# A change to a kernel

A Trainium2 kernel in raw Bass. Each change is traced through the code before it is run; then its result is given, and at the end why.

## The inputs

From the reference program:

~~~python
kernel_name = 'mk_rec_standalone_d1_rec_r8_ede5ce'
_drawn_inputs = setup_inputs
def setup_inputs(seed: int=0):
    np.random.seed(seed)
    _w = jnp.asarray
    def _rec_inputs():
        import jax
        import jax.numpy as jnp
        _rk = jax.random.key(seed)
        r_mask = jax.random.randint(jax.random.fold_in(_rk, 1), (512, 200), 0, 2, jnp.int32)
        return r_mask
    r_mask = _rec_inputs()
    def _L0_rec_setup():
        import jax, jax.numpy as jnp
        import numpy as np
        B, S, D = (512, 200, 64)
        POS_DIM = 2
        H1, H2 = (80, 40)
        NEG_INF = -1000000000.0
        key = jax.random.key(seed)
        ks = jax.random.split(key, 12)
        scale = lambda fan_in: 1.0 / np.sqrt(fan_in)
        return {'sequence_emb': jax.random.normal(ks[0], (B, S, D), dtype=jnp.float32), 'target_emb': jax.random.normal(ks[1], (B, D), dtype=jnp.float32), 'mask': jax.random.randint(ks[2], (B, S), 0, 2, dtype=jnp.int32), 'pos_emb': jax.random.normal(ks[3], (S, POS_DIM), dtype=jnp.float32) * 0.02, 'proj_w': jax.random.normal(ks[4], (D + POS_DIM, D), dtype=jnp.float32) * scale(D + POS_DIM), 'proj_b': jnp.zeros((D,), dtype=jnp.float32), 'w1': jax.random.normal(ks[5], (4 * D, H1), dtype=jnp.float32) * scale(4 * D), 'b1': jnp.zeros((H1,), dtype=jnp.float32), 'w2': jax.random.normal(ks[6], (H1, H2), dtype=jnp.float32) * scale(H1), 'b2': jnp.zeros((H2,), dtype=jnp.float32), 'w3': jax.random.normal(ks[7], (H2, 1), dtype=jnp.float32) * scale(H2), 'b3': jnp.zeros((1,), dtype=jnp.float32)}
    _L0_rec_all = _L0_rec_setup()
    _L0_rec_in = {k: v for k, v in _L0_rec_all.items() if k in ('sequence_emb', 'target_emb', 'pos_emb', 'proj_w', 'proj_b', 'w1', 'b1', 'w2', 'b2', 'w3', 'b3')}
    del _L0_rec_all
    return {'r_mask': r_mask, 'L0_rec_sequence_emb': _L0_rec_in['sequence_emb'], 'L0_rec_target_emb': _L0_rec_in['target_emb'], 'L0_rec_pos_emb': _L0_rec_in['pos_emb'], 'L0_rec_proj_w': _L0_rec_in['proj_w'], 'L0_rec_proj_b': _L0_rec_in['proj_b'], 'L0_rec_w1': _L0_rec_in['w1'], 'L0_rec_b1': _L0_rec_in['b1'], 'L0_rec_w2': _L0_rec_in['w2'], 'L0_rec_b2': _L0_rec_in['b2'], 'L0_rec_w3': _L0_rec_in['w3'], 'L0_rec_b3': _L0_rec_in['b3']}
def setup_inputs(seed=0):
    import zlib
    import numpy as np
    out = dict(_drawn_inputs(seed))
    spreads = {'L0_rec_proj_b': (0.0, 2.0), 'L0_rec_b1': (0.0, 2.0), 'L0_rec_b2': (0.0, 2.0)}
    factors = {'L0_rec_pos_emb': 64.0}
    for name, (base, spread) in spreads.items():
        noise = np.random.default_rng([zlib.crc32(name.encode()), seed]).standard_normal(out[name].shape)
        drawn = base * np.exp(spread * noise) if base else spread * noise
        out[name] = jnp.asarray(drawn.astype(out[name].dtype))
    for name, factor in factors.items():
        out[name] = (out[name] * factor).astype(out[name].dtype)
    return out
~~~

## The kernel

This version passes the check below. Lines that stand in the diff are not repeated here, as marked.

~~~python
import concourse.bass as bass
from concourse import mybir
from contextlib import ExitStack
def din_attention_program(nc, r_mask, seq, target, pos_emb, proj_w, proj_b, w1, b1, w2, b2, w3, b3, out):
    fp32 = mybir.dt.float32
    i32 = mybir.dt.int32
    ALU = mybir.AluOpType
    ACT = mybir.ActivationFunctionType
    AX = mybir.AxisListType
    B, S, D = seq.shape
    H1, H2 = w2.shape
    POS = pos_emb.shape[1]
    P = 128
    Q = B // P
    NP = S // 2
    NQ = S // 4
# ... lines 17 to 57 stand in the diff
            return ctx.enter_context(nc.psum_tensor(name, [P, n], fp32))
# ... lines 59 to 64 stand in the diff
        proj_t2 = sb("proj_t2", [D, 2, D])
        proj_p2 = sb("proj_p2", [POS, 2, D])
        proj_b2 = sb("proj_b2", [P, 1])
        w1_sb = sb("w1_sb", [P, 4, H1])
        w1a, w1b, w1c, w1d = (w1_sb[:, n, :] for n in range(4))
# ... lines 70 to 105 stand in the diff
        E = [sb(f"E{r}", [P, Q, BLK + 1]) for r in range(2)]
        mix = sb("mix", [P, Q, BLK, D + 1])
# ... lines 108 to 119 stand in the diff
        s_small = sem("first_biases_loaded")
        s_w2 = sem("w2_loaded")
        s_late = sem("w3_and_biases_loaded")
        s_mask = sem("mask_loaded")
        s_zero = sem("columns_cleared")
        s_set = sem("gpsimd_setup")
# ... lines 126 to 133 stand in the diff
        s_za = sem("targets_added_first_units")
        s_zb = sem("targets_added_last_units")
        s_ha = sem("hidden1_first_units_done")
        s_hb = sem("hidden1_last_units_done")
        s_l2 = sem("layer2_done")
        s_g = sem("hidden2_done")
        s_l3 = sem("layer3_done")
        s_rows = sem("rows_copied")
        s_st = sem("scores_transposed")
        s_fill = sem("scores_preset")
        s_soft = sem("softmax_step")
        s_exp = sem("exp_done")
        s_mix = sem("block_read")
        s_tree = sem("sum_step")
        s_sum = sem("block_summed")
# ... lines 149 to 185 stand in the diff
            sp.wait_ge(s_fin, 2)
            sp.dma_start(out_v, result[:, :, :]).then_inc(s_out, 16)
            sp.wait_ge(s_out, 16)
        @block.scalar
        def _(act):
# ... lines 191 to 250 stand in the diff
            pe.wait_ge(s_set, 2)
            for q in range(Q):
                last = nc.tensor.transpose(pA[0:D, q * P:(q + 1) * P], tgt_sb[:, q, :], ident[:, :])
            last.then_inc(s_pset, 1)
            pe.wait_ge(s_proj, 16 * N_PROJ)
# ... lines 256 to 393 stand in the diff
            steps = 1
            for c in range(NBLK):
# ... lines 396 to 401 stand in the diff
                    pool.wait_ge(s_sum, c)
                if c + 2 < NBLK:
                    nc.gpsimd.memset(masked[c % 2][:, :, 1:BLK + 1], NEG_INF).then_inc(s_fill, 1)
                nc.gpsimd.tensor_tensor(mix[:, :, 0:n, 0:D], seq_sb[c % RING][:, :, 0:n, :],
                                        e[:, :, 1:n + 1].unsqueeze(3).to_broadcast([P, Q, n, D]), ALU.mult)\
                  .then_inc(s_mix, 1)
                nc.gpsimd.tensor_copy(mix[:, :, 0:n, D], e[:, :, 1:n + 1]).then_inc(s_tree, 1)
                nc.gpsimd.tensor_tensor(acc[:, :, :], acc[:, :, :], e[:, :, 0:1].to_broadcast([P, Q, D + 1]), ALU.mult)\
                  .then_inc(s_tree, 1)
                steps += 2
                pool.wait_ge(s_mix, c + 1)
                while n > 1:
                    n //= 2
                    pool.wait_ge(s_tree, steps)
                    nc.gpsimd.tensor_tensor(mix[:, :, 0:n, :], mix[:, :, 0:n, :], mix[:, :, n:2 * n, :], ALU.add)\
                      .then_inc(s_tree, 1)
                    steps += 1
                pool.wait_ge(s_tree, steps)
                nc.gpsimd.tensor_tensor(acc[:, :, :], acc[:, :, :], mix[:, :, 0, :], ALU.add).then_inc(s_sum, 1)
# ... lines 421 to 444 stand in the diff
                half = slice(h * D, (h + 1) * D)
                nc.vector.tensor_tensor(wB[half, 0, h, :], w1_sb[half, 1, HALF:H1], w1_sb[half, 2, HALF:H1],
                                        ALU.subtract)
                nc.vector.tensor_copy(wB[half, 1, h, :], w1_sb[half, 3, HALF:H1])
# ... lines 449 to 491 stand in the diff
                    dve.wait_ge(s_mask, 16)
                nc.vector.copy_predicated(
                    masked[c % 2][:, :, 1:n + 1].rearrange("p q (j x) -> p q j x", j=NT),
                    mask_i[:, :, c * BLK:c * BLK + n].rearrange("p q (j x) -> p q j x", j=NT),
                    scores).then_inc(s_soft, 1)
                dve.wait_ge(s_soft, SOFT * c + 1)
                nc.vector.tensor_reduce(new_max, masked[c % 2][:, :, 0:n + 1], AX.X, ALU.max).then_inc(s_soft, 1)
                dve.wait_ge(s_soft, SOFT * c + 2)
                if c >= 2:
                    dve.wait_ge(s_exp, c - 1)
# ... lines 502 to 534 stand in the diff
            nc.vector.tensor_tensor(result[:, :, :], acc[:, :, 0:D], inv[:, :, :].to_broadcast([P, Q, D]), ALU.mult)\
              .then_inc(s_fin, 1)
_INS = ['r_mask', 'L0_rec_sequence_emb', 'L0_rec_target_emb', 'L0_rec_pos_emb', 'L0_rec_proj_w', 'L0_rec_proj_b',
        'L0_rec_w1', 'L0_rec_b1', 'L0_rec_w2', 'L0_rec_b2', 'L0_rec_w3', 'L0_rec_b3']
def kernel(**inputs):
    import numpy as _np
    import concourse.bacc as _bacc
    from concourse import mybir as _mybir
    from concourse.bass_utils import run_bass_kernel_spmd as _run
    nc = _bacc.Bacc("TRN2", target_bir_lowering=False, num_devices=1)
    arrays, args = {}, []
    for name in _INS:
        a = _np.ascontiguousarray(inputs[name])
        arrays[f"in_{name}"] = a
        args.append(nc.dram_tensor(f"in_{name}", a.shape, _mybir.dt.from_np(a.dtype), kind="ExternalInput").ap())
    b, _, d = inputs['L0_rec_sequence_emb'].shape
    out = nc.dram_tensor("out_dram", (b, d), _mybir.dt.float32, kind="ExternalOutput").ap()
    din_attention_program(nc, *args, out)
    r = _run(nc, [arrays], core_ids=[0])
    return r.results[0]["out_dram"]
~~~

## The check

Each version is built for the chip and then run in the instruction-level simulator with its race detector on. The run must end, and the outputs must be finite and agree with the reference within bounds. A version can fail by a data race, a semaphore race, a deadlock, NaN or inf, wrong values, a read of memory that it has not written, or a refusal by the build. The simulator fills memory that was never written with NaN and refuses most reads of bytes that still belong to an earlier tile.

## Change 1, to the kernel above

~~~diff
--- before.py
+++ after.py
@@ -17,41 +17,34 @@
     NGRP = S // 8
     BLK = 16
     NBLK = -(-S // BLK)
-    PPB = BLK // 2
     TILE = 32
     NT = P // TILE
-    PPT = PPB // NT
+    PPT = BLK // 2 // NT
+    SQ = B // TILE
     HALF = 64
     HB = H1 - HALF
     NEG_INF = -1000000000.0
     LOWEST = -3.0e38
-    NX, NZA, NZB, NG, RING = 8, 4, 2, 2, 4
-    FIRST = 4
-    L1_LAG, HID_LAG = 1, 1
-    L1B_LAG, ZB_LAG, HB_LAG, L2_LAG, G_LAG = 1, 2, 2, 2, 3
-    L3_LAG, ROWS_LAG, ST_LAG, SOFT_LAG, EXP_LAG = 3, 4, 4, 4, 4
-    END = NQ + 4
+    NX, NZA, NZB, NG, RING, SQRING = 8, 4, 2, 12, 2, 4
     def steps_of(c):
         return min(BLK, S - c * BLK)
     def pairs_of(c):
         return steps_of(c) // 2
     def last_pair(c):
         return (c * BLK + steps_of(c)) // 2 - 1
-    def group_ending(u):
-        return u // 2 if 0 <= u < NQ and u % 2 == 1 else None
     def block_of_last_group(g):
         c = g * 8 // BLK
         return c if 0 <= g < NGRP and 4 * g + 3 == last_pair(c) else None
-    def block_ending(u):
-        g = group_ending(u)
-        return None if g is None else block_of_last_group(g)
-    seq_v = seq.rearrange("(p q) s d -> p q s d", q=Q)
-    mask_v = r_mask.rearrange("(p q) s -> p q s", q=Q)
-    tgt_v = target.rearrange("(p q) d -> p q d", q=Q)
-    out_v = out.rearrange("(p q) d -> p q d", q=Q)
+    L2_LAG, L3_LAG, ST_LAG = 1, 2, 3
+    END = NGRP + ST_LAG
+    seq_v = seq.rearrange("(q p) s d -> p q s d", p=P)
+    seq_sq = seq.rearrange("(r k) (m i) (h d) -> i h r k m d", r=TILE, i=2, h=2)
+    mask_v = r_mask.rearrange("(q p) s -> p q s", p=P)
+    tgt_v = target.rearrange("(q p) d -> p q d", p=P)
+    out_v = out.rearrange("(q p) d -> p q d", p=P)
     ctx = ExitStack()
     with ctx:
-        ctx.enter_context(nc.allow_non_contiguous_dma(reason="a few small vectors and the transposed position table"))
+        ctx.enter_context(nc.allow_non_contiguous_dma(reason="squares of 32 features, small vectors, the position table"))
         def sb(name, shape, dt=fp32):
             return ctx.enter_context(nc.sbuf_tensor(name, shape, dt))
         def ps(name, n=512):
@@ -59,6 +52,7 @@
         def sem(name):
             return ctx.enter_context(nc.semaphore(name))
         seq_sb = [sb(f"seq_sb{r}", [P, Q, BLK, D]) for r in range(RING)]
+        squares = [sb(f"squares{r}", [P, SQ, 4, TILE]) for r in range(SQRING)]
         mask_i = sb("mask_i", [P, Q, S], i32)
         tgt_sb = sb("tgt_sb", [P, Q, D])
         pos_t = sb("pos_t", [POS, S])
@@ -70,36 +64,38 @@
         b1_a = sb("b1_a", [1, 2, HALF])
         b1_b = sb("b1_b", [1, 8, HB])
         w2_raw = sb("w2_raw", [H1, H2])
+        w2_two = sb("w2_two", [P, H2])
         b2_2 = sb("b2_2", [P, 1])
         w3_2 = sb("w3_2", [P, 1])
         b3_sb = sb("b3_sb", [P, 1])
         ident = sb("ident", [P, P])
         ones = sb("ones", [P, 1])
-        ones_row = sb("ones_row", [1, 512])
+        first_act = sb("first_act", [P, 1])
         w_seq = sb("w_seq", [P, H1])
         wB = sb("wB", [P, 3, 2, HB])
-        w_tgtA = sb("w_tgtA", [D, 2, HALF])
-        w_tgtB = sb("w_tgtB", [D, 8, HB])
+        w_tgt2 = sb("w_tgt2", [P, P])
         tgt_t = sb("tgt_t", [D, 512])
         T2 = sb("T2", [P, 512])
         P_t = sb("P_t", [D, S])
         P_pair = sb("P_pair", [P, NP])
         UA = sb("UA", [P, 512])
         UB = sb("UB", [P, 512])
+        b1_2 = sb("b1_2", [P, 2])
         VA = sb("VA", [P, S])
         VB = sb("VB", [P, NGRP])
         w2s = sb("w2s", [H1, 2, HALF])
-        w2AB = sb("w2AB", [P, 3, HALF])
-        w2A = w2AB[:, 0, :]
-        w2B = w2AB[:, 1:3, :].rearrange("k a m -> k (a m)")
+        w2A = sb("w2A", [P, HALF])
+        w2B = sb("w2B", [P, 2, HALF])
+        repeat = sb("repeat", [H1, 8, HB])
+        parity = sb("parity", [P, 2, 1])
         w3s = sb("w3s", [P, PPT, TILE])
         bias2 = sb("bias2", [P, 1])
         bias3 = sb("bias3", [P, 1])
-        X1 = [sb(f"X1_{r}", [P, 512]) for r in range(NX)]
+        X1 = [sb(f"X1_{r}", [P, 4, 512]) for r in range(NX // 4)]
         X2 = [sb(f"X2_{r}", [P, 512]) for r in range(NX)]
         HidA = [sb(f"HidA{r}", [P, 2, 512]) for r in range(NZA)]
         HidB = [sb(f"HidB{r}", [P, 512]) for r in range(NZB)]
-        G = [[sb(f"G{r}_{m}", [P, 512]) for m in range(PPB)] for r in range(NG)]
+        G = [sb(f"G{r}", [P, 512]) for r in range(NG)]
         rows = sb("rows", [P, 512])
         masked = [sb(f"masked{r}", [P, Q, BLK + 1]) for r in range(2)]
         shifted = [sb(f"shifted{r}", [P, Q, BLK + 1]) for r in range(2)]
@@ -108,12 +104,13 @@
         acc = sb("acc", [P, Q, D + 1])
         inv = sb("inv", [P, Q, 1])
         result = sb("result", [P, Q, D])
-        pTr = [ps(f"pTr{i}") for i in range(2)]
         pA = ps("pA", 1024)
+        pL3, pST = pA[:, 0:512], pA[:, 512:1024]
+        pB = ps("pB")
+        pT = ps("pT")
         pL2 = [ps(f"pL2{i}") for i in range(4)]
-        pB, pL3, pST = pL2[0], pL2[1], pL2[2]
         s_seq = [sem(f"seq_loaded{r}") for r in range(RING)]
-        s_seq0 = sem("first_steps_loaded")
+        s_sq = [sem(f"squares_loaded{r}") for r in range(SQRING)]
         s_tgt = sem("target_loaded")
         s_proj = sem("projection_loaded")
         s_w1 = sem("w1_loaded")
@@ -126,8 +123,7 @@
         s_pset = sem("tensor_setup")
         s_vset = sem("vector_setup")
         s_aset = sem("scalar_setup")
-        s_tr = sem("pair_transposed")
-        s_x1 = sem("pair_copied")
+        s_x1 = sem("quad_transposed")
         s_x2 = sem("products_written")
         s_l1a = sem("layer1_first_units_done")
         s_l1b = sem("layer1_last_units_done")
@@ -149,37 +145,46 @@
         s_fin = sem("final_step")
         s_out = sem("output_stored")
         SOFT = 4
-        TGT_T, P_SET, W_SET, V_SET, W2_SET, W3_SET, UA_SET, UB_SET, BIAS_SET = range(1, 10)
-        TGT_TR, P_MM, T_MM, V_MM, UA_MM, UB_MM, SUM2_MM, SUM3_MM = range(1, 9)
-        N_PROJ, N_W1, N_SMALL, N_LATE = 3, 2, 2, 15
+        TGT_T, P_SET, W_SET, B1_SET, V_SET, W2_SET, W3_SET, U_SET, BIAS_SET = range(1, 10)
+        TGT_TR, P_MM, T_MM, B1_MM, V_MM, U_MM, W2_MM, SUM_MM = range(1, 9)
+        N_PROJ, N_W1, N_SMALL, N_W2, N_LATE = 3, 2, 4, 3, 5
         block = ctx.enter_context(nc.Block())
+        def load_squares(queue, g, j):
+            i, h = divmod(j, 2)
+            queue.dma_start(squares[g % SQRING][j * TILE:(j + 1) * TILE, :, :, :],
+                            seq_sq[i, h, :, :, 4 * g:4 * g + 4, :]).then_inc(s_sq[g % SQRING], 16)
         @block.sync
         def _(sp):
             sp.dma_start(tgt_sb[:, :, :], tgt_v).then_inc(s_tgt, 16)
             sp.dma_start(proj_t2[:, :, :], proj_w[0:D, :].unsqueeze(1).to_broadcast([D, 2, D])).then_inc(s_proj, 16)
+            for j in range(2):
+                load_squares(sp, 0, j)
             sp.dma_start(w1_sb[0:D, :, :], w1.rearrange("(n d) h -> d n h", d=D)).then_inc(s_w1, 16)
             for h in range(2):
                 sp.dma_start(proj_b2[h * D:(h + 1) * D, :], proj_b.rearrange("(d a) -> d a", a=1))\
                   .then_inc(s_small, 16)
-            b1_row = b1.rearrange("(a h) -> a h", a=1)
-            sp.dma_start(b1_a[:, :, :], b1_row[:, 0:HALF].unsqueeze(1).to_broadcast([1, 2, HALF])).then_inc(s_w2, 16)
-            sp.dma_start(b1_b[:, :, :], b1_row[:, HALF:H1].unsqueeze(1).to_broadcast([1, 8, HB])).then_inc(s_w2, 16)
-            sp.dma_start(seq_sb[0][:, :, FIRST:BLK, :], seq_v[:, :, FIRST:BLK, :]).then_inc(s_seq[0], 16)
-            sp.dma_start(w2_raw[:, :], w2).then_inc(s_w2, 16)
+            for j in range(4):
+                load_squares(sp, 1, j)
             sp.wait_ge(s_zero, 1)
-            for h in range(2):
-                sp.dma_start(w2AB[h * HALF:(h + 1) * HALF, 0, 0:H2], w2[0:HALF, :]).then_inc(s_late, 16)
-                for j in range(4):
-                    at = 32 * j + HB * h
-                    sp.dma_start(w2AB[at:at + HB, 1 + h, 0:H2], w2[HALF:H1, :]).then_inc(s_late, 16)
             for h in range(2):
                 sp.dma_start(b2_2[h * HALF:h * HALF + H2, :], b2.rearrange("(h a) -> h a", a=1)).then_inc(s_late, 16)
                 sp.dma_start(w3_2[h * HALF:h * HALF + H2, :], w3).then_inc(s_late, 16)
             sp.dma_start(b3_sb[:, :], b3.rearrange("(a b) -> a b", a=1).to_broadcast([P, 1])).then_inc(s_late, 16)
-            sp.dma_start(mask_i[:, :, :], mask_v).then_inc(s_mask, 16)
-            for c in range(1, NBLK):
-                if c >= RING:
-                    sp.wait_ge(s_mix, c - RING + 1)
+            for g in range(2, NGRP):
+                if g >= SQRING:
+                    sp.wait_ge(s_x1, 2 * (g - SQRING) + 2)
+                for j in range(4):
+                    load_squares(sp, g, j)
+                if g == 2:
+                    sp.dma_start(mask_i[:, :, :], mask_v).then_inc(s_mask, 16)
+                if g % 2 == 1:
+                    c = (g - 3) // 2
+                    if c >= RING:
+                        sp.wait_ge(s_mix, c - RING + 1)
+                    sp.dma_start(seq_sb[c % RING][:, :, :, :], seq_v[:, :, c * BLK:(c + 1) * BLK, :])\
+                      .then_inc(s_seq[c % RING], 16)
+            for c in range((NGRP - 4) // 2 + 1, NBLK):
+                sp.wait_ge(s_mix, c - RING + 1)
                 n = steps_of(c)
                 sp.dma_start(seq_sb[c % RING][:, :, 0:n, :], seq_v[:, :, c * BLK:c * BLK + n, :])\
                   .then_inc(s_seq[c % RING], 16)
@@ -191,60 +196,59 @@
             act.dma_start(proj_p2[:, :, :], proj_w[D:D + POS, :].unsqueeze(1).to_broadcast([POS, 2, D]))\
                .then_inc(s_proj, 16)
             act.dma_start(pos_t[:, :], pos_emb.rearrange("s j -> j s")).then_inc(s_proj, 16)
+            for j in range(2, 4):
+                load_squares(act, 0, j)
             act.dma_start(w1_sb[D:2 * D, :, :], w1.rearrange("(n d) h -> d n h", d=D)).then_inc(s_w1, 16)
-            act.dma_start(seq_sb[0][:, :, 0:FIRST, :], seq_v[:, :, 0:FIRST, :]).then_inc(s_seq0, 16)
+            b1_row = b1.rearrange("(a h) -> a h", a=1)
+            act.dma_start(b1_a[:, :, :], b1_row[:, 0:HALF].unsqueeze(1).to_broadcast([1, 2, HALF])).then_inc(s_small, 16)
+            act.dma_start(b1_b[:, :, :], b1_row[:, HALF:H1].unsqueeze(1).to_broadcast([1, 8, HB])).then_inc(s_small, 16)
+            act.wait_ge(s_set, 1)
+            nc.scalar.activation(first_act[:, :], ones[:, :], ACT.Tanh)
             act.wait_ge(s_pset, T_MM)
-            act.wait_ge(s_small, 16 * N_SMALL)
-            nc.scalar.activation(T2[:, :], pA[:, 512:1024], ACT.Identity, bias=proj_b2[:, 0:1]).then_inc(s_aset, 1)
-            def copy_pair(p):
-                act.wait_ge(s_tr, p + 1)
-                if p >= NX:
-                    act.wait_ge(s_l1b, (p - NX) // 4 + 1)
-                nc.scalar.activation(X1[p % NX][:, :], pTr[p % 2][:, :], ACT.Copy).then_inc(s_x1, 1)
+            nc.scalar.activation(T2[:, :], pT[:, :], ACT.Copy).then_inc(s_aset, 1)
+            act.dma_start(w2_raw[:, :], w2).then_inc(s_w2, 16)
+            for h in range(2):
+                act.dma_start(w2_two[h * HALF:(h + 1) * HALF, :], w2[0:HALF, :]).then_inc(s_w2, 16)
+            def first_units(u):
+                act.wait_ge(s_za, u + 1)
+                for i in range(2):
+                    h = HidA[u % NZA][:, i, :]
+                    last = nc.scalar.activation(h, h, ACT.Tanh, scale=0.5, bias=VA[:, 4 * u + i:4 * u + i + 1])
+                last.then_inc(s_ha, 1)
             def second_layer(p):
-                c, m = divmod(p, PPB)
                 act.wait_ge(s_l2, p // 4 + 1)
-                if c >= NG and m == 0:
-                    act.wait_ge(s_l3, c - NG + 1)
+                if p >= NG:
+                    act.wait_ge(s_l3, (p - NG) * 2 // BLK + 1)
                 if p == 0:
                     act.wait_ge(s_vset, BIAS_SET)
-                nc.scalar.activation(G[c % NG][m][:, :], pL2[p % 4][:, :], ACT.Tanh, scale=0.5, bias=bias2[:, 0:1])\
+                nc.scalar.activation(G[p % NG][:, :], pL2[p % 4][:, :], ACT.Tanh, scale=0.5, bias=bias2[:, 0:1])\
                   .then_inc(s_g, 1)
-            for u in range(END):
-                c = block_ending(u - ROWS_LAG)
+            for n in range(END):
+                g = n - L2_LAG
+                if 0 <= g < NGRP:
+                    act.wait_ge(s_zb, g + 1)
+                    nc.scalar.activation(HidB[g % NZB][:, :], HidB[g % NZB][:, :], ACT.Tanh, scale=0.5,
+                                         bias=VB[:, g:g + 1]).then_inc(s_hb, 1)
+                if n < NGRP:
+                    first_units(2 * n)
+                if 0 <= g < NGRP:
+                    for j in range(4):
+                        second_layer(4 * g + j)
+                c = block_of_last_group(n - L3_LAG)
                 if c is not None:
                     act.wait_ge(s_l3, c + 1)
                     if c > 0:
                         act.wait_ge(s_st, c)
-                    nc.scalar.activation(rows[:, :], pL3[:, :], ACT.Identity, bias=bias3[:, 0:1]).then_inc(s_rows, 1)
-                g2 = group_ending(u - G_LAG)
-                if g2 is not None:
-                    second_layer(4 * g2)
-                if u < NQ:
-                    copy_pair(2 * u)
-                    copy_pair(2 * u + 1)
-                if g2 is not None:
-                    for j in range(1, 4):
-                        second_layer(4 * g2 + j)
-                g = group_ending(u - HB_LAG)
-                if g is not None:
-                    act.wait_ge(s_zb, g + 1)
-                    nc.scalar.activation(HidB[g % NZB][:, :], HidB[g % NZB][:, :], ACT.Tanh, scale=0.5,
-                                         bias=VB[:, g:g + 1]).then_inc(s_hb, 1)
-                v = u - HID_LAG
-                if 0 <= v < NQ:
-                    act.wait_ge(s_za, v + 1)
-                    for i in range(2):
-                        h = HidA[v % NZA][:, i, :]
-                        last = nc.scalar.activation(h, h, ACT.Tanh, scale=0.5, bias=VA[:, 4 * v + i:4 * v + i + 1])
-                    last.then_inc(s_ha, 1)
-                c = block_ending(u - EXP_LAG)
+                    nc.scalar.activation(rows[:, :].rearrange("p (r k) -> p r k", k=SQ), pL3.rearrange("p (k r) -> p r k", r=TILE), ACT.Identity, bias=bias3[:, 0:1]).then_inc(s_rows, 1)
+                if n < NGRP:
+                    first_units(2 * n + 1)
+                c = block_of_last_group(n - ST_LAG)
                 if c is not None:
                     act.wait_ge(s_soft, SOFT * c + 3)
                     if c >= 2:
                         act.wait_ge(s_sum, c - 1)
-                    n = steps_of(c) + 1
-                    nc.scalar.activation(E[c % 2][:, :, 0:n], shifted[c % 2][:, :, 0:n], ACT.Exp).then_inc(s_exp, 1)
+                    w = steps_of(c) + 1
+                    nc.scalar.activation(E[c % 2][:, :, 0:w], shifted[c % 2][:, :, 0:w], ACT.Exp).then_inc(s_exp, 1)
         @block.tensor
         def _(pe):
             pe.wait_ge(s_tgt, 16)
@@ -256,138 +260,141 @@
             nc.tensor.matmul(pL2[0][:, 0:S], proj_p2[:, :, :].rearrange("k a m -> k (a m)"), pos_t[:, :],
                              start=True, stop=True).then_inc(s_pset, 1)
             pe.wait_ge(s_vset, TGT_T)
-            nc.tensor.matmul(pA[:, 512:1024], proj_t2[:, :, :].rearrange("k a m -> k (a m)"), tgt_t[:, :],
+            nc.tensor.matmul(pT[:, :], proj_t2[:, :, :].rearrange("k a m -> k (a m)"), tgt_t[:, :],
                              start=True, stop=True).then_inc(s_pset, 1)
-            w_tgtA_2d = w_tgtA[:, :, :].rearrange("k a m -> k (a m)")
-            w_tgtB_2d = w_tgtB[:, :, :].rearrange("k a m -> k (a m)")
+            pe.wait_ge(s_small, 16 * N_SMALL)
+            nc.tensor.matmul(pL2[3][:, 0:1], b1_a[:, :, :].rearrange("k a m -> k (a m)"), ones[0:1, :],
+                             start=True, stop=True)
+            nc.tensor.matmul(pL2[3][:, 1:2], b1_b[:, :, :].rearrange("k a m -> k (a m)"), ones[0:1, :],
+                             start=True, stop=True).then_inc(s_pset, 1)
             def wB_2d(n):
                 return wB[:, n, :, :].rearrange("k a m -> k (a m)")
             def setup_biases():
                 pe.wait_ge(s_vset, W_SET)
-                nc.tensor.matmul(pL2[1][:, 0:S], w_tgtA_2d, P_t[:, :], start=True, stop=True)
+                nc.tensor.matmul(pL2[1][:, 0:S], w_tgt2[0:D, :], P_t[:, :], start=True, stop=True)
                 for j in range(4):
                     last = nc.tensor.matmul(pL2[2][32 * j:32 * j + 32, 0:NGRP], wB_2d(2), P_pair[:, j:NP:4],
                                             start=True, stop=True)
                 last.then_inc(s_pset, 1)
             def setup_targets():
                 pe.wait_ge(s_aset, 1)
+                nc.tensor.matmul(pL2[0][:, :], w_tgt2[0:D, :], T2[0:D, :], start=True, stop=True)
+                nc.tensor.matmul(pB[:, :], w_tgt2[D:2 * D, :], T2[D:2 * D, :], start=True, stop=True)\
+                  .then_inc(s_pset, 1)
+            def setup_layer2():
+                pe.wait_ge(s_vset, V_SET)
                 pe.wait_ge(s_set, 3)
-                pe.wait_ge(s_w2, 16 * 3)
-                nc.tensor.matmul(pL2[3][:, :], w_tgtA_2d, T2[0:D, :], start=True, stop=False)
-                nc.tensor.matmul(pL2[3][:, :], b1_a[:, :, :].rearrange("k a m -> k (a m)"), ones_row[:, :],
-                                 start=False, stop=True).then_inc(s_pset, 1)
-                nc.tensor.matmul(pL2[0][:, :], w_tgtB_2d, T2[0:D, :], start=True, stop=False)
-                nc.tensor.matmul(pL2[0][:, :], b1_b[:, :, :].rearrange("k a m -> k (a m)"), ones_row[:, :],
-                                 start=False, stop=True).then_inc(s_pset, 1)
-            def setup_sums():
+                pe.wait_ge(s_w2, 16 * N_W2)
+                nc.tensor.matmul(pL2[2][:, 0:H2], repeat[HALF:H1, :, :].rearrange("k a m -> k (a m)"),
+                                 w2_raw[HALF:H1, :], start=True, stop=True).then_inc(s_pset, 1)
                 pe.wait_ge(s_vset, W3_SET)
                 nc.tensor.matmul(pL2[1][:, 0:1], w2s[:, :, :].rearrange("k a m -> k (a m)"), ones[0:H1, :],
-                                 start=True, stop=True).then_inc(s_pset, 1)
+                                 start=True, stop=True)
                 nc.tensor.matmul(pL2[1][:, 8:9], w3s[0:H2, 0, 0:1].to_broadcast([H2, P]), ones[0:H2, :],
                                  start=True, stop=True).then_inc(s_pset, 1)
-            def transpose_pair(p):
-                c, s = divmod(2 * p, BLK)
-                if p == 0:
-                    pe.wait_ge(s_seq0, 16)
-                elif s == (FIRST if c == 0 else 0):
-                    pe.wait_ge(s_seq[c % RING], 16 * (c // RING + 1))
-                if p >= 2:
-                    pe.wait_ge(s_x2, p - 1)
-                for q in range(Q):
-                    last = nc.tensor.transpose(
-                        pTr[p % 2][:, q * P:(q + 1) * P],
-                        seq_sb[c % RING][:, q, s:s + 2, :].rearrange("p s d -> p (s d)"), ident[:, :])
-                last.then_inc(s_tr, 1)
+            def x1(p):
+                return X1[p // 4 % 2][:, p % 4, :]
+            def x2(p):
+                return X2[p % NX][:, :]
             def layer1_first(u):
                 pe.wait_ge(s_x2, 2 * u + 2)
                 if u >= 1:
                     pe.wait_ge(s_za, u)
-                for w, x in ((w_seq[:, 0:HALF], X1), (w1_sb[:, 3, 0:HALF], X2)):
+                for w, x in ((w_seq[:, 0:HALF], x1), (w1_sb[:, 3, 0:HALF], x2)):
                     for k in range(2):
                         for i in range(2):
                             half = slice(i * D, (i + 1) * D)
                             last = nc.tensor.matmul(pA[k * HALF:(k + 1) * HALF, i * 512:(i + 1) * 512], w[half, :],
-                                                    x[(2 * u + k) % NX][half, :], start=(x is X1), stop=(x is X2))
+                                                    x(2 * u + k)[half, :], start=(x is x1), stop=(x is x2))
                 last.then_inc(s_l1a, 1)
             def layer1_last(g):
                 if g >= 1:
-                    pe.wait_ge(s_g, 4 * (g - 1) + 1)
-                for n, x in ((0, X1), (1, X2)):
+                    pe.wait_ge(s_zb, g)
+                for n, x in ((0, x1), (1, x2)):
                     for j in range(4):
-                        last = nc.tensor.matmul(pB[32 * j:32 * j + 32, :], wB_2d(n), x[(4 * g + j) % NX][:, :],
+                        last = nc.tensor.matmul(pB[32 * j:32 * j + 32, :], wB_2d(n), x(4 * g + j),
                                                 start=(n == 0), stop=(n == 1))
                 last.then_inc(s_l1b, 1)
-            def layer2(g):
-                c = block_of_last_group(g - 1) if g >= 1 else None
+            def layer2_first(g):
+                if g >= 1:
+                    pe.wait_ge(s_g, 4 * g)
+                else:
+                    pe.wait_ge(s_vset, BIAS_SET)
                 for k in range(2):
                     u = 2 * g + k
                     pe.wait_ge(s_ha, u + 1)
-                    if k == 0:
-                        pe.wait_ge(s_zb, g + 1)
-                        if g >= 1:
-                            pe.wait_ge(s_g, 4 * g)
-                        if c is not None:
-                            pe.wait_ge(s_rows, c + 1)
-                    elif c is not None:
-                        pe.wait_ge(s_soft, SOFT * (c + 1))
                     for i in range(2):
                         for r in range(2):
                             half = slice(r * HALF, (r + 1) * HALF)
                             nc.tensor.matmul(pL2[2 * k + r][i * HALF:(i + 1) * HALF, :], w2A[half, :],
                                              HidA[u % NZA][half, i, :], start=True, stop=False)
+            def layer2_last(g):
                 pe.wait_ge(s_hb, g + 1)
                 for j in range(4):
                     quarter = slice(32 * j, 32 * j + 32)
-                    last = nc.tensor.matmul(pL2[j][:, :], w2B[quarter, :], HidB[g % NZB][quarter, :],
-                                            start=False, stop=True)
+                    last = nc.tensor.matmul(pL2[j][:, :], w2B[quarter, :, :].rearrange("k a m -> k (a m)"),
+                                            HidB[g % NZB][quarter, :], start=False, stop=True)
                 last.then_inc(s_l2, 1)
-            def layer3(c):
+            def layer3(c, quads):
+                pe.wait_ge(s_za, quads)
+                if c > 0:
+                    pe.wait_ge(s_rows, c)
                 pe.wait_ge(s_g, last_pair(c) + 1)
                 per = pairs_of(c) // NT
                 for k in range(per):
                     for j in range(NT):
-                        last = nc.tensor.matmul(pL3[j * TILE:(j + 1) * TILE, :], w3s[:, k, :],
-                                                G[c % NG][j * per + k][:, :], start=(k == 0), stop=(k == per - 1))
+                        p = c * BLK // 2 + j * per + k
+                        last = nc.tensor.matmul(pL3[j * TILE:(j + 1) * TILE, :], w3s[:, k, :], G[p % NG][:, :],
+                                                start=(k == 0), stop=(k == per - 1))
                 last.then_inc(s_l3, 1)
-            def transpose_scores(c):
+            def transpose_scores(c, quads):
+                pe.wait_ge(s_za, quads)
+                if c > 0:
+                    pe.wait_ge(s_soft, SOFT * c)
                 pe.wait_ge(s_rows, c + 1)
                 for q in range(Q):
                     last = nc.tensor.transpose(pST[:, q * P:(q + 1) * P], rows[:, q * P:(q + 1) * P], ident[:, :])
                 last.then_inc(s_st, 1)
-            for u in range(END):
-                if u < NQ:
-                    transpose_pair(2 * u)
-                    transpose_pair(2 * u + 1)
-                if u == 0:
-                    setup_biases()
-                    setup_targets()
-                if u == 1:
-                    setup_sums()
-                c = block_ending(u - ST_LAG)
+            setup_biases()
+            setup_targets()
+            pe.wait_ge(s_vset, U_SET)
+            for n in range(END):
+                if n < NGRP:
+                    c = block_of_last_group(n - 1 - L3_LAG)
+                    if c is not None:
+                        pe.wait_ge(s_rows, c + 1)
+                    c = block_of_last_group(n - 1 - ST_LAG)
+                    if c is not None:
+                        pe.wait_ge(s_soft, SOFT * (c + 1))
+                    layer1_first(2 * n)
+                g = n - L2_LAG
+                if 0 <= g < NGRP:
+                    layer2_first(g)
+                if n < NGRP:
+                    layer1_first(2 * n + 1)
+                if n == 0:
+                    setup_layer2()
+                if 0 <= g < NGRP:
+                    layer2_last(g)
+                c = block_of_last_group(n - ST_LAG)
                 if c is not None:
-                    transpose_scores(c)
-                v = u - L1_LAG
-                if 0 <= v < NQ:
-                    layer1_first(v)
-                g = group_ending(u - L1B_LAG)
-                if g is not None:
-                    layer1_last(g)
-                g = group_ending(u - L2_LAG)
-                if g is not None:
-                    if g == 0:
-                        pe.wait_ge(s_vset, BIAS_SET)
-                    layer2(g)
-                c = block_ending(u - L3_LAG)
+                    transpose_scores(c, min(2 * n + 2, NQ))
+                c = block_of_last_group(n - L3_LAG)
                 if c is not None:
-                    layer3(c)
+                    layer3(c, min(2 * n + 2, NQ))
+                if n < NGRP:
+                    layer1_last(n)
         @block.gpsimd
         def _(pool):
+            nc.gpsimd.memset(ones[:, :], 1.0)
             nc.gpsimd.memset(ident[:, :], 0.0).then_inc(s_set, 1)
-            nc.gpsimd.memset(ones[:, :], 1.0)
             pool.wait_ge(s_set, 1)
             nc.gpsimd.affine_select(out=ident[:, :], in_=ident[:, :], compare_op=ALU.not_equal, fill=1.0, base=0,
                                     pattern=[[-1, P]], channel_multiplier=1).then_inc(s_set, 1)
-            nc.gpsimd.memset(ones_row[:, :], 1.0).then_inc(s_set, 1)
+            pool.wait_ge(s_set, 2)
+            nc.gpsimd.tensor_copy(repeat[HALF:H1, :, :], ident[HALF:H1, HALF:H1].unsqueeze(1).to_broadcast([HB, 8, HB]))\
+              .then_inc(s_set, 1)
+            pool.wait_ge(s_set, 3)
             for r in range(2):
                 nc.gpsimd.memset(masked[r][:, :, 1:BLK + 1], NEG_INF).then_inc(s_fill, 1)
             nc.gpsimd.memset(acc[:, :, :], 0.0).then_inc(s_tree, 1)
@@ -396,6 +403,7 @@
                 n = steps_of(c)
                 e = E[c % 2]
                 pool.wait_ge(s_exp, c + 1)
+                pool.wait_ge(s_seq[c % RING], 16 * (c // RING + 1))
                 if c == 0:
                     pool.wait_ge(s_tree, steps)
                 else:
@@ -421,24 +429,45 @@
         @block.vector
         def _(dve):
             nc.vector.memset(b2_2[:, :], 0.0)
-            nc.vector.memset(w2AB[:, :, :], 0.0)
             nc.vector.memset(w3_2[:, :], 0.0).then_inc(s_zero, 1)
             nc.vector.memset(wB[:, :, :, :], 0.0).then_inc(s_zero, 1)
             nc.vector.memset(w2s[:, :, :], 0.0)
+            nc.vector.memset(w2A[:, :], 0.0)
+            nc.vector.memset(w2B[:, :, :], 0.0)
             nc.vector.memset(w3s[:, :, :], 0.0)
             nc.vector.memset(masked[0][:, :, 0:1], LOWEST)
+            def transpose_quad(u):
+                g, k = divmod(u, 2)
+                dve.wait_ge(s_sq[g % SQRING], 64 * (g // SQRING + 1))
+                if g >= 2:
+                    dve.wait_ge(s_l1b, g - 1)
+                nc.vector.transpose(X1[g % 2][:, 2 * k:2 * k + 2, :],
+                                    squares[g % SQRING][:, :, 2 * k:2 * k + 2, :].rearrange("p k m d -> p m k d"))\
+                  .then_inc(s_x1, 1)
+            def products(u):
+                dve.wait_ge(s_x1, u + 1)
+                for p in (2 * u, 2 * u + 1):
+                    if p >= NX:
+                        dve.wait_ge(s_l1b, (p - NX) // 4 + 1)
+                    nc.vector.scalar_tensor_tensor(out=X2[p % NX][:, :], in0=pT[:, :], scalar=P_pair[:, p:p + 1],
+                                                   in1=X1[p // 4 % 2][:, p % 4, :], op0=ALU.add, op1=ALU.mult)\
+                      .then_inc(s_x2, 1)
             dve.wait_ge(s_pset, TGT_TR)
-            nc.vector.tensor_copy(tgt_t[:, :], pA[0:D, 0:512]).then_inc(s_vset, 1)
+            nc.vector.tensor_copy(tgt_t[:, :].rearrange("d (k r) -> d k r", r=TILE),
+                                  pA[0:D, 0:512].rearrange("d (r k) -> d k r", k=SQ)).then_inc(s_vset, 1)
             dve.wait_ge(s_pset, P_MM)
-            nc.vector.tensor_copy(P_t[:, :], pL2[0][0:D, 0:S])
+            dve.wait_ge(s_small, 16 * N_SMALL)
+            nc.vector.tensor_scalar(P_t[:, :], pL2[0][0:D, 0:S], proj_b2[0:D, 0:1], None, ALU.add)
             for h in range(2):
                 half = slice(h * D, (h + 1) * D)
-                last = nc.vector.tensor_copy(P_pair[half, :], pL2[0][half, h:S:2])
+                last = nc.vector.tensor_scalar(P_pair[half, :], pL2[0][half, h:S:2], proj_b2[half, 0:1], None, ALU.add)
             last.then_inc(s_vset, 1)
             dve.wait_ge(s_w1, 16 * N_W1)
-            for w, n, h0, h1 in ((w_tgtA, 2, 0, HALF), (w_tgtB, 8, HALF, H1)):
-                nc.vector.tensor_tensor(w[:, :, :], w1_sb[0:D, 0, h0:h1].unsqueeze(1).to_broadcast([D, n, h1 - h0]),
-                                        w1_sb[0:D, 2, h0:h1].unsqueeze(1).to_broadcast([D, n, h1 - h0]), ALU.add)
+            for h, n, h0, h1 in ((0, 2, 0, HALF), (1, 8, HALF, H1)):
+                half = slice(h * D, (h + 1) * D)
+                nc.vector.tensor_tensor(w_tgt2[half, :].rearrange("p (n h) -> p n h", n=n),
+                                        w1_sb[half, 0, h0:h1].unsqueeze(1).to_broadcast([D, n, h1 - h0]),
+                                        w1_sb[half, 2, h0:h1].unsqueeze(1).to_broadcast([D, n, h1 - h0]), ALU.add)
             nc.vector.tensor_tensor(w_seq[:, :], w1b, w1c, ALU.subtract)
             dve.wait_ge(s_zero, 2)
             for h in range(2):
@@ -449,43 +478,52 @@
                 last = nc.vector.tensor_tensor(wB[half, 2, h, :], w1_sb[half, 0, HALF:H1], w1_sb[half, 2, HALF:H1],
                                                ALU.add)
             last.then_inc(s_vset, 1)
-            def targets_and_biases():
-                dve.wait_ge(s_pset, V_MM)
-                for h in range(2):
-                    half = slice(h * HALF, (h + 1) * HALF)
-                    nc.vector.tensor_scalar(VA[half, 0:S - 2 * h], pL2[1][half, 2 * h:S], 0.5, None, ALU.mult)
-                nc.vector.tensor_scalar(VB[:, :], pL2[2][:, 0:NGRP], 0.5, None, ALU.mult).then_inc(s_vset, 1)
-                dve.wait_ge(s_w2, 16 * 3)
-                dve.wait_ge(s_late, 16 * N_LATE)
-                nc.vector.tensor_scalar(w2AB[:, :, :], w2AB[:, :, :], 0.5, None, ALU.mult)
+            transpose_quad(0)
+            dve.wait_ge(s_vset, W_SET)
+            dve.wait_ge(s_aset, 1)
+            products(0)
+            dve.wait_ge(s_pset, B1_MM)
+            nc.vector.tensor_copy(b1_2[:, :], pL2[3][:, 0:2]).then_inc(s_vset, 1)
+            dve.wait_ge(s_vset, B1_SET)
+            dve.wait_ge(s_pset, V_MM)
+            for h in range(2):
+                half = slice(h * HALF, (h + 1) * HALF)
+                nc.vector.tensor_scalar(VA[half, 0:S - 2 * h], pL2[1][half, 2 * h:S], b1_2[half, 0:1], 0.5,
+                                        ALU.add, ALU.mult)
+            nc.vector.tensor_scalar(VB[:, :], pL2[2][:, 0:NGRP], b1_2[:, 1:2], 0.5, ALU.add, ALU.mult).then_inc(s_vset, 1)
+            dve.wait_ge(s_w2, 16 * N_W2)
+            nc.vector.tensor_scalar(w2A[:, 0:H2], w2_two[:, :], 0.5, None, ALU.mult)
+            for i in range(2):
+                last = nc.vector.tensor_scalar(w2s[:, i, 0:H2], w2_raw[:, :], 0.5, None, ALU.mult)
+            last.then_inc(s_vset, 1)
+            dve.wait_ge(s_late, 16 * N_LATE)
+            flat = w3s[:, :, :].rearrange("p k c -> p (k c)")
+            for i in range(2):
+                half = slice(i * HALF, i * HALF + H2)
+                last = nc.vector.tensor_scalar(flat[half, i::TILE + 2],
+                                               w3_2[half, :].to_broadcast([H2, PPT]), 0.5, None, ALU.mult)
+            last.then_inc(s_vset, 1)
+            dve.wait_ge(s_pset, U_MM)
+            nc.vector.tensor_copy(UA[:, :], pL2[0][:, :])
+            nc.vector.tensor_copy(UB[:, :], pB[:, :]).then_inc(s_vset, 1)
+            transpose_quad(1)
+            products(1)
+            def layer2_weights():
+                dve.wait_ge(s_set, 2)
+                nc.vector.tensor_reduce(parity[:, :, :], ident[:, :].rearrange("p (j i h) -> p i j h", j=4, i=2), AX.XY,
+                                        ALU.add).then_inc(s_zero, 1)
+                dve.wait_ge(s_zero, 3)
+                dve.wait_ge(s_pset, W2_MM)
                 for i in range(2):
-                    last = nc.vector.tensor_scalar(w2s[:, i, 0:H2], w2_raw[:, :], 0.5, None, ALU.mult)
-                last.then_inc(s_vset, 1)
-                flat = w3s[:, :, :].rearrange("p k c -> p (k c)")
-                for i in range(2):
-                    half = slice(i * HALF, i * HALF + H2)
-                    last = nc.vector.tensor_scalar(flat[half, i::TILE + 2],
-                                                   w3_2[half, :].to_broadcast([H2, PPT]), 0.5, None, ALU.mult)
-                last.then_inc(s_vset, 1)
-                dve.wait_ge(s_pset, UA_MM)
-                nc.vector.tensor_copy(UA[:, :], pL2[3][:, :]).then_inc(s_vset, 1)
-                dve.wait_ge(s_pset, UB_MM)
-                nc.vector.tensor_copy(UB[:, :], pL2[0][:, :]).then_inc(s_vset, 1)
-            def later_biases():
-                dve.wait_ge(s_pset, SUM3_MM)
+                    nc.vector.tensor_scalar(w2B[:, i, 0:H2], pL2[2][:, 0:H2], parity[:, i, :], 0.5, ALU.mult, ALU.mult)
+                dve.wait_ge(s_pset, SUM_MM)
                 nc.vector.tensor_scalar(bias2[:, :], pL2[1][:, 0:1], b2_2[:, 0:1], 0.5, ALU.add, ALU.mult)
                 nc.vector.tensor_tensor(bias3[:, :], pL2[1][:, 8:9], b3_sb[:, :], ALU.add).then_inc(s_vset, 1)
-            def products(p):
-                dve.wait_ge(s_x1, p + 1)
-                if p >= NX:
-                    dve.wait_ge(s_l1b, (p - NX) // 4 + 1)
-                nc.vector.scalar_tensor_tensor(out=X2[p % NX][:, :], in0=T2[:, :], scalar=P_pair[:, p:p + 1],
-                                               in1=pTr[p % 2][:, :], op0=ALU.add, op1=ALU.mult).then_inc(s_x2, 1)
-            new_max = pST[:, :].rearrange("p (q x) -> p q x", q=Q)[:, :, TILE - 1:TILE]
+            new_max = pST.rearrange("p (q x) -> p q x", q=Q)[:, :, TILE - 1:TILE]
             def softmax_step(c):
                 n = steps_of(c)
                 x = n // NT
-                scores = pST[:, :].rearrange("p (q j x) -> p q j x", q=Q, j=NT)[:, :, :, 0:x]
+                scores = pST.rearrange("p (q j x) -> p q j x", q=Q, j=NT)[:, :, :, 0:x]
                 dve.wait_ge(s_st, c + 1)
                 dve.wait_ge(s_fill, c + 1)
                 if c == 0:
@@ -502,33 +540,37 @@
                 nc.vector.tensor_tensor(shifted[c % 2][:, :, 0:n + 1], masked[c % 2][:, :, 0:n + 1],
                                         new_max.to_broadcast([P, Q, n + 1]), ALU.subtract).then_inc(s_soft, 1)
                 nc.vector.tensor_copy(masked[(c + 1) % 2][:, :, 0:1], new_max).then_inc(s_soft, 1)
-            for u in range(END):
-                g = group_ending(u - ZB_LAG)
-                if g is not None:
-                    dve.wait_ge(s_l1b, g + 1)
-                    if g >= NZB:
-                        dve.wait_ge(s_l2, g - NZB + 1)
-                    nc.vector.tensor_tensor(HidB[g % NZB][:, :], pB[:, :], UB[:, :], ALU.add).then_inc(s_zb, 1)
-                if u == 0:
-                    dve.wait_ge(s_vset, P_SET)
-                    dve.wait_ge(s_aset, 1)
-                if u < NQ:
-                    products(2 * u)
-                    products(2 * u + 1)
-                if u == 0:
-                    targets_and_biases()
-                    later_biases()
-                    dve.wait_ge(s_vset, UB_SET)
-                c = block_ending(u - SOFT_LAG)
+            def targets_first(u):
+                dve.wait_ge(s_l1a, u + 1)
+                if u >= NZA:
+                    dve.wait_ge(s_l2, (u - NZA) // 2 + 1)
+                nc.vector.tensor_tensor(HidA[u % NZA][:, :, :], pA[:, :].rearrange("p (i b) -> p i b", i=2),
+                                        UA[:, :].unsqueeze(1).to_broadcast([P, 2, 512]), ALU.add).then_inc(s_za, 1)
+            def targets_last(g):
+                dve.wait_ge(s_l1b, g + 1)
+                if g >= NZB:
+                    dve.wait_ge(s_l2, g - NZB + 1)
+                nc.vector.tensor_tensor(HidB[g % NZB][:, :], pB[:, :], UB[:, :], ALU.add).then_inc(s_zb, 1)
+            dve.wait_ge(s_vset, U_SET)
+            for n in range(END):
+                if 0 <= n - 1 < NGRP:
+                    targets_last(n - 1)
+                if n + 1 < NGRP:
+                    transpose_quad(2 * n + 2)
+                if n < NGRP:
+                    targets_first(2 * n)
+                if n + 1 < NGRP:
+                    products(2 * n + 2)
+                    transpose_quad(2 * n + 3)
+                if n < NGRP:
+                    targets_first(2 * n + 1)
+                if n == 0:
+                    layer2_weights()
+                c = block_of_last_group(n - ST_LAG)
                 if c is not None:
                     softmax_step(c)
-                v = u - L1_LAG
-                if 0 <= v < NQ:
-                    dve.wait_ge(s_l1a, v + 1)
-                    if v >= NZA:
-                        dve.wait_ge(s_l2, (v - NZA) // 2 + 1)
-                    nc.vector.tensor_tensor(HidA[v % NZA][:, :, :], pA[:, :].rearrange("p (i b) -> p i b", i=2),
-                                            UA[:, :].unsqueeze(1).to_broadcast([P, 2, 512]), ALU.add).then_inc(s_za, 1)
+                if n + 1 < NGRP:
+                    products(2 * n + 3)
             dve.wait_ge(s_sum, NBLK)
             nc.vector.reciprocal(inv[:, :, :], acc[:, :, D:D + 1]).then_inc(s_fin, 1)
             dve.wait_ge(s_fin, 1)
~~~

### Trace

**Step 1, the hunks in order.**
- Constants: NX=8, NZA=4, NZB=2, NG=12, RING=2, SQRING=4, SQ=16; batch views become "(q p)", and `seq_sq` is new.
- Buffers: `squares` ×4, `w2_two`, `w_tgt2`, `b1_2`, `repeat` and `parity` are new; X1 is two tiles of [P,4,512]; G is flat.
- PSUM: pTr goes; pB and pT are new; pL3/pST become the halves of pA.
- Semaphores: `s_sq` is added, `s_seq0` and `s_tr` go; V/P step numbers are renumbered.
- sync: squares, mask and seq interleaved. scalar: b1/w2 loads, no pair copies. tensor: no pair transposes, new setup and order. gpsimd: `repeat`, a seq wait. vector: 32×32 transposes, new setup and order.

**Step 2, space.** PSUM: pA 2 banks, pB 1, pT 1, pL2 4, so 8 of 8. SBUF: seq falls from 65536 to 32768 bytes, G from 32768 to 24576, squares add 32768 (8192×4). The small additions are under 2 KiB and the removals exceed them, so there is net shrinkage from a passing size.

**Step 3, layout.** `seq_sq` has b=16r+k and step 2m+i; quadrant j=2i+h holds partitions r. Does the block transpose land right? Input is (m, k, d) in blocks of 32, so output partition 32j+d=64i+32h+d, column 32k+r. That is the old pair layout with batch column permuted. `tgt_t` is written "d (k r)" from pA "d (r k)", the same permutation. `rows` undoes it: "(r k)" from pL3 "(k r)". Scores then transpose at q*P+p, matching the "(q p)" views of mask, seq and out. Consistent.

**Step 4, operand legality.** The Trainium skill's VectorE page says its transpose works on 32×32 blocks, SBUF to SBUF, which is exactly what is wanted. Input has free dims 2,16,32, output 2,512, with 1024 elements each. Whether the builder demands equal ranks is not printed. The squares DMA has shape [32,16,4,32] with 128-byte runs: 2048 runs over k=16 engines, 128 each, far below 65,535. Four dims on one DMA are new here; the Trainium skill does not say whether the builder takes them. This remains a residual risk. `scalar_tensor_tensor` takes one PSUM tensor (pT) and one SBUF; legal by the PSUM page.

**Step 5, bias algebra.** T2 loses proj_b, while P_t and P_pair gain it. The product uses pT+P_pair, so the bias appears once. U uses T2 without it, V uses P_t with it: once. b1 moves from U to VA/VB as `(V+b1)*0.5`, matching scale=0.5. b1_a and b1_b reach `b1_2` through K=1 matmuls with `ones[0:1]`, written before the ident memset and covered by `s_set` 2. Two starts in one bank, columns 0 and 1: a start clears bits, not data. Sound.

**Step 6, layer-2 weights.** `repeat[64:80]` is ident 16×16 eight times, so pL2[2][16a+h]=w2[64+h]. `parity` sums ident over j and h, giving 1 where (p//16)%2==i. w2B is then nonzero on 32j+16i..+16, the old `at = 32*j + HB*h` placement. Parity is read after `wait_ge(s_zero, 3)`; that increment is the third, all from VectorE. The [P,2,1] output has the right element count for XY.

**Step 7, setup counts.** s_pset: 1 TGT, 2 P, 3 T, 4 B1, 5 V, 6 U, 7 W2, 8 SUM, in TensorE's order. s_vset: 1 TGT_T, 2 P, 3 W, 4 B1, 5 V, 6 W2, 7 W3, 8 U, 9 BIAS. s_small 2+2=4, s_w2 1+2=3, s_late 2·2+1=5. Does U overwrite pL2[0] early? `setup_biases` waits W_SET, after the P reads. UB leaves pB before U_SET, which TensorE awaits. `setup_layer2` waits V_SET before rewriting pL2[2] and pL2[1]; layer2_first(0) waits BIAS_SET. ScalarE and VectorE both read pT, but VectorE waits `s_aset` first.

**Step 8, first trips.** Before its loop VectorE does quads 0 and 1, so s_x2=4. TensorE n=0: layer1_first(0) needs 2; layer1_first(1) needs 4 and s_za 1; then setup_layer2, layer1_last(0). VectorE n=0: quad 2, targets 0, products 2, quad 3, targets 1, weights (W2_MM and SUM_MM already issued without needing them), products 3. No cycle.

**Step 9, rings.** Quad of group g waits s_l1b≥g-1, so layer1_last(g-2) has read X1[g%2], and layer1_first ran earlier on that queue, where matmuls complete in order. X2 p=8 waits s_l1b 1. HidA u=4 waits s_l2 1; HidB g=2 waits s_l2 1. G p=12 waits s_l3 1, p=20 waits 2 (slot 8 held block 1): right. Squares g=4 waits s_x1≥2, both quads of group 0; 64 per group cannot mix generations since both transposes follow the wait.

**Step 10, pA shared with pL3/pST.** Could layer1_first overwrite scores? Block 0 ends at g=1: layer3(0) at n=3 waits s_za 8, and n=4 begins with s_rows 1. transpose_scores(0) at n=4 waits s_za 10, and n=5 begins with s_soft 4, after the last pST read. Groups 23 and 24 both end blocks: at n=26 come transpose_scores(11) and layer3(12), the latter waiting s_rows 12; at n=27 transpose_scores(12) waits s_soft 48. `rows` for c=12 waits s_st 12. No bank is shared at once.

**Step 11, mid-trip cycle.** At n, ScalarE stalls for s_l3 before first_units(2n+1). TensorE's layer3 needs s_za 2n+2; VectorE's targets_first(2n+1) needs s_l1a 2n+2, s_l2≥n-1, and quads of group n+1 with s_l1b≥n: all earlier. The s_g it needs comes from ScalarE's n-1. It moves.

**Step 12, sync queue.** At g=7, c=2 waits s_mix 1, needing exp(0) at n=4, hence groups up to 5; groups through 7 are already issued. In general g=2c+3 needs group 2c+1. The tail loop runs c=11,12. GpSimd now waits `s_seq[c % RING]` itself; the slot is reused only after s_mix of c-2, so neither data nor counts overlap.

**Step 13, forecast.** No ordering or value fault was found. The riskiest new access is the layer-1 write over pA after scores, closed by `pe.wait_ge(s_soft, SOFT * (c + 1))` and `pe.wait_ge(s_rows, c + 1)`. What doubt remains lies with the builder accepting the four-dim squares DMA and the transpose operands. A pass is expected.

Verdict before the run: it passes the check (chance of passing: 74 in 100).

### Result

The version passed the check. It also gave the right result on a Trainium2 chip.

## Why change 1 passed

A near version failed with a data race:

~~~text
RaceCondition: Serialization hazard (Pool instruction with Q7 core 0 writing SBUF partitions 64-79 then Pool instruction with Q7 core 4 writing SBUF partitions 64-79): the earlier instruction is Pool instruction #9 and engine Pool is only synchronized with Pool instructions through #8 when the current instruction issues; two Q7 cores both reading, or both writing, the same 16 SBUF partitions at the same time can corrupt data and hang the Pool engine (seen on trn2 hardware). Make the Pool engine wait for the earlier instruction's completion before it issues the current one.
Earlier instruction:
[cut]
~~~

From that version to this one:

~~~diff
--- before.py
+++ after.py
@@ -338,4 +338,6 @@
             def layer3(c, quads):
                 pe.wait_ge(s_za, quads)
+                if c > 0:
+                    pe.wait_ge(s_rows, c)
                 pe.wait_ge(s_g, last_pair(c) + 1)
                 per = pairs_of(c) // NT
@@ -348,4 +350,6 @@
             def transpose_scores(c, quads):
                 pe.wait_ge(s_za, quads)
+                if c > 0:
+                    pe.wait_ge(s_soft, SOFT * c)
                 pe.wait_ge(s_rows, c + 1)
                 for q in range(Q):
@@ -391,4 +395,5 @@
             nc.gpsimd.tensor_copy(repeat[HALF:H1, :, :], ident[HALF:H1, HALF:H1].unsqueeze(1).to_broadcast([HB, 8, HB]))\
               .then_inc(s_set, 1)
+            pool.wait_ge(s_set, 3)
             for r in range(2):
                 nc.gpsimd.memset(masked[r][:, :, 1:BLK + 1], NEG_INF).then_inc(s_fill, 1)
~~~

The near version broke in GpSimd's setup. `nc.gpsimd.tensor_copy(repeat[HALF:H1, :, :], ...)` starts at partition 64 and covers 16 partitions. Cores are counted from the operand's start, so core 0 writes 64-79. The next instruction, `nc.gpsimd.memset(masked[r][:, :, 1:BLK + 1], NEG_INF)`, starts at partition 0, so core 4 serves 64-79.

Different tensors do not help: the rule, stated by the message, is that two cores must not both read, or both write, the same 16 partitions at once. The GPSIMD page of the Trainium skill adds that consecutive Pool instructions are not a barrier between cores.

The line that keeps it right is `pool.wait_ge(s_set, 3)` after the copy; the copy's own `.then_inc(s_set, 1)` supplies the third count. The other two waits in the diff are on TensorE and have no part in this Pool message. In the near version the Pool line is missing, and the message reports core 0 then core 4 writing 64-79, synchronized only through #8 while #9 is outstanding. The copy is the only printed Pool write starting at 64, so #9 is that copy; the later one is likely the first `masked` memset.

On the way in, `pool.wait_ge(s_set, 2)` orders the copy behind `affine_select`, which writes the whole of `ident` from partition 0.

The trace in hindsight. The outcome was right, but no step reached the place where the near version broke. Step 6 checked the values in `repeat` and never which Q7 cores write partitions 64-79. Step 1 listed for gpsimd only "`repeat`, a seq wait" and left out the new `s_set` waits. Step 13 named the pA reuse as riskiest; its waits do close that reuse, and the steps on rings, counts and queue order hold when recounted.

One remark is false as worded: step 4 says that four dims on one DMA are new, but the earlier kernel already loaded `seq_sb[0][:, :, FIRST:BLK, :]`, which has four; only there the last two run on contiguously, while the last two of `seq_sq` do not. Step 4 left open whether the builder takes the four-dim squares DMA and the transpose operands; the pass and the correct chip result settle both.

To carry over. When a change adds a Pool instruction whose operand starts at a partition other than 0, map each core's 16 partitions from that start and check for a completion wait between it and Pool neighbours that reach the same partitions through another core, even when the tensors differ.
